# Attention block: the high and low split of the second half of the values moved to unit 3 in the Vector and Pool programs

A Trainium2 kernel in raw Bass, reviewed for correctness before it was run.

## The reference

~~~python
import numpy as np
import jax
import jax.numpy as jnp
def _softmax(x, axis=-1):
    return jax.nn.softmax(x, axis=axis)
def _gelu(x):
    return jax.nn.gelu(x, approximate=True)
def _silu(x):
    return jax.nn.silu(x)
def _sigmoid(x):
    return jax.nn.sigmoid(x)
def _layernorm(x, axis=-1, eps=1e-05):
    m = jnp.mean(x, axis=axis, keepdims=True)
    v = jnp.var(x, axis=axis, keepdims=True)
    return (x - m) / jnp.sqrt(v + eps)
def _scatter_add(tgt, idx, src, axis=0):
    return tgt.at[idx].add(src)
def _segment_sum(src, seg, n):
    return jax.ops.segment_sum(src, seg, n)
kernel_name = 'mk_cond_seq_d2_seqx_r4_6e86b5'
def setup_inputs(seed: int=0):
    np.random.seed(seed)
    _w = jnp.asarray
    def _rec_inputs():
        import jax
        import jax.numpy as jnp
        _rk = jax.random.key(seed)
        x = 7.22e-05 + 1 * jax.random.normal(jax.random.fold_in(_rk, 1), (128, 64, 256), jnp.float32)
        _lenS = 64 - jax.random.randint(jax.random.fold_in(_rk, 7), (128,), 0, max(1, 64 // 4) + 1, jnp.int32)
        _lenS2 = 64 - jax.random.randint(jax.random.fold_in(_rk, 8), (128,), 0, max(1, 64 // 4) + 1, jnp.int32)
        cond_1024 = 0.00782532 + 1.00527 * jax.random.normal(jax.random.fold_in(_rk, 11), (128, 256), jnp.float32)
        _validS = jnp.arange(64)[None, :] < _lenS[:, None]
        _validS2 = jnp.arange(64)[None, :] < _lenS2[:, None]
        _causal = jnp.tril(jnp.ones((64, 64), dtype=bool))
        mask_BxS_bk1 = jnp.broadcast_to(_validS[:, :], (128, 64))
        return (x, cond_1024, mask_BxS_bk1)
    x, cond_1024, mask_BxS_bk1 = _rec_inputs()
    def _L0_cond_setup():
        import jax, jax.numpy as jnp
        import numpy as np
        B, N, C = (8, 256, 256)
        H = 16
        HD = C // H
        MLP = 4 * C
        EPS = 1e-06
        def _layernorm(x):
            mu = jnp.mean(x, axis=-1, keepdims=True)
            var = jnp.mean((x - mu) ** 2, axis=-1, keepdims=True)
            return (x - mu) * jax.lax.rsqrt(var + EPS)
        def _modulate(x, shift, scale):
            return x * (1.0 + scale[:, None, :]) + shift[:, None, :]
        def _attention(x, padding_mask, qkv_w, qkv_b, proj_w, proj_b):
            b, n, cdim = x.shape
            qkv = x @ qkv_w.T + qkv_b
            qkv = qkv.reshape(b, n, 3, H, HD).transpose(2, 0, 3, 1, 4)
            q, k, v = (qkv[0], qkv[1], qkv[2])
            scale = HD ** (-0.5)
            attn = jnp.einsum('bhnd,bhmd->bhnm', q, k) * scale
            mask = padding_mask[:, None, :] & padding_mask[:, :, None]
            attn = jnp.where(mask[:, None, :, :], attn, -1000000000.0)
            attn = jax.nn.softmax(attn, axis=-1)
            out = jnp.einsum('bhnm,bhmd->bhnd', attn, v)
            out = out.transpose(0, 2, 1, 3).reshape(b, n, cdim)
            return out @ proj_w.T + proj_b
        key = jax.random.key(seed)
        ks = jax.random.split(key, 12)
        x = jax.random.normal(ks[0], (B, N, C), dtype=jnp.float32)
        c = jax.random.normal(ks[1], (B, C), dtype=jnp.float32)
        lengths = jax.random.randint(ks[2], (B,), N // 2, N + 1)
        padding_mask = jnp.arange(N)[None, :] < lengths[:, None]
        s = 0.02
        qkv_w = jax.random.normal(ks[3], (3 * C, C), dtype=jnp.float32) * s
        qkv_b = jnp.zeros((3 * C,), dtype=jnp.float32)
        proj_w = jax.random.normal(ks[4], (C, C), dtype=jnp.float32) * s
        proj_b = jnp.zeros((C,), dtype=jnp.float32)
        fc1_w = jax.random.normal(ks[5], (MLP, C), dtype=jnp.float32) * s
        fc1_b = jnp.zeros((MLP,), dtype=jnp.float32)
        fc2_w = jax.random.normal(ks[6], (C, MLP), dtype=jnp.float32) * s
        fc2_b = jnp.zeros((C,), dtype=jnp.float32)
        ada_w = jax.random.normal(ks[7], (6 * C, C), dtype=jnp.float32) * s
        ada_b = jnp.zeros((6 * C,), dtype=jnp.float32)
        return {'x': x, 'c': c, 'padding_mask': padding_mask, 'qkv_w': qkv_w, 'qkv_b': qkv_b, 'proj_w': proj_w, 'proj_b': proj_b, 'fc1_w': fc1_w, 'fc1_b': fc1_b, 'fc2_w': fc2_w, 'fc2_b': fc2_b, 'ada_w': ada_w, 'ada_b': ada_b}
    _L0_cond_all = _L0_cond_setup()
    _L0_cond_in = {k: v for k, v in _L0_cond_all.items() if k in ('qkv_w', 'qkv_b', 'proj_w', 'proj_b', 'fc1_w', 'fc1_b', 'fc2_w', 'fc2_b', 'ada_w', 'ada_b')}
    del _L0_cond_all
    def _L1_cond_setup():
        import jax, jax.numpy as jnp
        import numpy as np
        D = 256
        H = 16
        HD = 4 * D
        B, T = (4, 256)
        EPS = 1e-05
        def _layernorm(x, g, b):
            mu = jnp.mean(x, axis=-1, keepdims=True)
            var = jnp.mean(jnp.square(x - mu), axis=-1, keepdims=True)
            return (x - mu) * jax.lax.rsqrt(var + EPS) * g + b
        def _attention(x, Wqkv, Wproj, bproj):
            b, t, c = x.shape
            hd = c // H
            qkv = (x @ Wqkv).reshape(b, t, 3, H, hd).transpose(2, 0, 3, 1, 4)
            q, k, v = (qkv[0], qkv[1], qkv[2])
            scale = hd ** (-0.5)
            scores = jnp.einsum('bhqd,bhkd->bhqk', q, k) * scale
            causal = jnp.tril(jnp.ones((t, t), bool))
            scores = jnp.where(causal, scores, -jnp.inf)
            attn = jax.nn.softmax(scores, axis=-1)
            out = jnp.einsum('bhqk,bhkd->bhqd', attn, v)
            out = out.transpose(0, 2, 1, 3).reshape(b, t, c)
            return out @ Wproj + bproj
        key = jax.random.key(seed)
        ks = jax.random.split(key, 12)
        s = 0.02
        return {'x': jax.random.normal(ks[0], (B, T, D), jnp.float32), 'condition': jax.random.normal(ks[1], (B, D), jnp.float32), 'Wqkv': jax.random.normal(ks[2], (D, 3 * D), jnp.float32) * s, 'Wproj': jax.random.normal(ks[3], (D, D), jnp.float32) * s, 'bproj': jnp.zeros((D,), jnp.float32), 'W1': jax.random.normal(ks[4], (D, HD), jnp.float32) * s, 'b1': jnp.zeros((HD,), jnp.float32), 'W2': jax.random.normal(ks[5], (HD, D), jnp.float32) * s, 'b2': jnp.zeros((D,), jnp.float32), 'g1': jnp.ones((D,), jnp.float32), 'be1': jnp.zeros((D,), jnp.float32), 'g2': jnp.ones((D,), jnp.float32), 'be2': jnp.zeros((D,), jnp.float32), 'Wada': jax.random.normal(ks[6], (D, 6 * D), jnp.float32) * s, 'bada': jax.random.normal(ks[7], (6 * D,), jnp.float32) * s}
    _L1_cond_all = _L1_cond_setup()
    _L1_cond_in = {k: v for k, v in _L1_cond_all.items() if k in ('Wqkv', 'Wproj', 'bproj', 'W1', 'b1', 'W2', 'b2', 'g1', 'be1', 'g2', 'be2', 'Wada', 'bada')}
    del _L1_cond_all
    return {'x': x, 'cond_1024': cond_1024, 'mask_BxS_bk1': mask_BxS_bk1, 'L0_cond_qkv_w': _L0_cond_in['qkv_w'], 'L0_cond_qkv_b': _L0_cond_in['qkv_b'], 'L0_cond_proj_w': _L0_cond_in['proj_w'], 'L0_cond_proj_b': _L0_cond_in['proj_b'], 'L0_cond_fc1_w': _L0_cond_in['fc1_w'], 'L0_cond_fc1_b': _L0_cond_in['fc1_b'], 'L0_cond_fc2_w': _L0_cond_in['fc2_w'], 'L0_cond_fc2_b': _L0_cond_in['fc2_b'], 'L0_cond_ada_w': _L0_cond_in['ada_w'], 'L0_cond_ada_b': _L0_cond_in['ada_b'], 'L1_cond_Wqkv': _L1_cond_in['Wqkv'], 'L1_cond_Wproj': _L1_cond_in['Wproj'], 'L1_cond_bproj': _L1_cond_in['bproj'], 'L1_cond_W1': _L1_cond_in['W1'], 'L1_cond_b1': _L1_cond_in['b1'], 'L1_cond_W2': _L1_cond_in['W2'], 'L1_cond_b2': _L1_cond_in['b2'], 'L1_cond_g1': _L1_cond_in['g1'], 'L1_cond_be1': _L1_cond_in['be1'], 'L1_cond_g2': _L1_cond_in['g2'], 'L1_cond_be2': _L1_cond_in['be2'], 'L1_cond_Wada': _L1_cond_in['Wada'], 'L1_cond_bada': _L1_cond_in['bada']}
def reference(x, cond_1024, mask_BxS_bk1, L0_cond_qkv_w, L0_cond_qkv_b, L0_cond_proj_w, L0_cond_proj_b, L0_cond_fc1_w, L0_cond_fc1_b, L0_cond_fc2_w, L0_cond_fc2_b, L0_cond_ada_w, L0_cond_ada_b, L1_cond_Wqkv, L1_cond_Wproj, L1_cond_bproj, L1_cond_W1, L1_cond_b1, L1_cond_W2, L1_cond_b2, L1_cond_g1, L1_cond_be1, L1_cond_g2, L1_cond_be2, L1_cond_Wada, L1_cond_bada):
    import jax
    import jax.numpy as jnp
    def _L0_cond_ref(x, c, padding_mask, qkv_w, qkv_b, proj_w, proj_b, fc1_w, fc1_b, fc2_w, fc2_b, ada_w, ada_b):
        import jax, jax.numpy as jnp
        import numpy as np
        B, N, C = (8, 256, 256)
        H = 16
        HD = C // H
        MLP = 4 * C
        EPS = 1e-06
        def _layernorm(x):
            mu = jnp.mean(x, axis=-1, keepdims=True)
            var = jnp.mean((x - mu) ** 2, axis=-1, keepdims=True)
            return (x - mu) * jax.lax.rsqrt(var + EPS)
        def _modulate(x, shift, scale):
            return x * (1.0 + scale[:, None, :]) + shift[:, None, :]
        def _attention(x, padding_mask, qkv_w, qkv_b, proj_w, proj_b):
            b, n, cdim = x.shape
            qkv = x @ qkv_w.T + qkv_b
            qkv = qkv.reshape(b, n, 3, H, HD).transpose(2, 0, 3, 1, 4)
            q, k, v = (qkv[0], qkv[1], qkv[2])
            scale = HD ** (-0.5)
            attn = jnp.einsum('bhnd,bhmd->bhnm', q, k) * scale
            mask = padding_mask[:, None, :] & padding_mask[:, :, None]
            attn = jnp.where(mask[:, None, :, :], attn, -1000000000.0)
            attn = jax.nn.softmax(attn, axis=-1)
            out = jnp.einsum('bhnm,bhmd->bhnd', attn, v)
            out = out.transpose(0, 2, 1, 3).reshape(b, n, cdim)
            return out @ proj_w.T + proj_b
        mod = jax.nn.silu(c) @ ada_w.T + ada_b
        shift_msa, scale_msa, gate_msa, shift_mlp, scale_mlp, gate_mlp = jnp.split(mod, 6, axis=1)
        h = _modulate(_layernorm(x), shift_msa, scale_msa)
        x = x + gate_msa[:, None, :] * _attention(h, padding_mask, qkv_w, qkv_b, proj_w, proj_b)
        h = _modulate(_layernorm(x), shift_mlp, scale_mlp)
        h = jax.nn.gelu(h @ fc1_w.T + fc1_b, approximate=True) @ fc2_w.T + fc2_b
        x = x + gate_mlp[:, None, :] * h
        return x
    def _L1_cond_ref(x, condition, Wqkv, Wproj, bproj, W1, b1, W2, b2, g1, be1, g2, be2, Wada, bada):
        import jax, jax.numpy as jnp
        import numpy as np
        D = 256
        H = 16
        HD = 4 * D
        B, T = (4, 256)
        EPS = 1e-05
        def _layernorm(x, g, b):
            mu = jnp.mean(x, axis=-1, keepdims=True)
            var = jnp.mean(jnp.square(x - mu), axis=-1, keepdims=True)
            return (x - mu) * jax.lax.rsqrt(var + EPS) * g + b
        def _attention(x, Wqkv, Wproj, bproj):
            b, t, c = x.shape
            hd = c // H
            qkv = (x @ Wqkv).reshape(b, t, 3, H, hd).transpose(2, 0, 3, 1, 4)
            q, k, v = (qkv[0], qkv[1], qkv[2])
            scale = hd ** (-0.5)
            scores = jnp.einsum('bhqd,bhkd->bhqk', q, k) * scale
            causal = jnp.tril(jnp.ones((t, t), bool))
            scores = jnp.where(causal, scores, -jnp.inf)
            attn = jax.nn.softmax(scores, axis=-1)
            out = jnp.einsum('bhqk,bhkd->bhqd', attn, v)
            out = out.transpose(0, 2, 1, 3).reshape(b, t, c)
            return out @ Wproj + bproj
        mod = jax.nn.silu(condition) @ Wada + bada
        sh_a, sc_a, gt_a, sh_m, sc_m, gt_m = jnp.split(mod, 6, axis=1)
        xn = _layernorm(x, g1, be1)
        xm = xn * (1.0 + sc_a[:, None, :]) + sh_a[:, None, :]
        x = x + gt_a[:, None, :] * _attention(xm, Wqkv, Wproj, bproj)
        xn = _layernorm(x, g2, be2)
        xm = xn * (1.0 + sc_m[:, None, :]) + sh_m[:, None, :]
        h = jax.nn.gelu(xm @ W1 + b1, approximate=False)
        x = x + gt_m[:, None, :] * (h @ W2 + b2)
        return x
    x = _L0_cond_ref(x, cond_1024, mask_BxS_bk1, L0_cond_qkv_w, L0_cond_qkv_b, L0_cond_proj_w, L0_cond_proj_b, L0_cond_fc1_w, L0_cond_fc1_b, L0_cond_fc2_w, L0_cond_fc2_b, L0_cond_ada_w, L0_cond_ada_b)
    x = _L1_cond_ref(x, cond_1024, L1_cond_Wqkv, L1_cond_Wproj, L1_cond_bproj, L1_cond_W1, L1_cond_b1, L1_cond_W2, L1_cond_b2, L1_cond_g1, L1_cond_be1, L1_cond_g2, L1_cond_be2, L1_cond_Wada, L1_cond_bada)
    return x
_drawn_inputs = setup_inputs
def setup_inputs(seed=0):
    import zlib
    import numpy as np
    out = dict(_drawn_inputs(seed))
    spreads = {'L0_cond_qkv_b': (0.0, 0.8),
     'L0_cond_proj_b': (0.0, 0.334),
     'L0_cond_fc1_b': (0.0, 0.8),
     'L0_cond_fc2_b': (0.0, 0.367),
     'L0_cond_ada_b': (0.0, 0.394),
     'L1_cond_bproj': (0.0, 1.081),
     'L1_cond_b1': (0.0, 2.0),
     'L1_cond_b2': (0.0, 1.131),
     'L1_cond_g1': (1.0, 0.6),
     'L1_cond_be1': (0.0, 0.8),
     'L1_cond_g2': (1.0, 0.6),
     'L1_cond_be2': (0.0, 2.0)}
    factors = {'L0_cond_qkv_w': 8.0,
     'L0_cond_proj_w': 6.464,
     'L1_cond_Wqkv': 7.895,
     'L1_cond_Wproj': 7.741,
     'L1_cond_bada': 8.0,
     'L1_cond_W1': 3.363}
    for name, (base, spread) in spreads.items():
        noise = np.random.default_rng([zlib.crc32(name.encode()), seed]).standard_normal(out[name].shape)
        drawn = base * np.exp(spread * noise) if base else spread * noise
        out[name] = jnp.asarray(drawn.astype(out[name].dtype))
    for name, factor in factors.items():
        out[name] = (out[name] * factor).astype(out[name].dtype)
    return out
~~~

## The kernel before

This version passed the check below.

Parts that the change does not touch are left out, as marked.

~~~python
from contextlib import ExitStack
import concourse.bass as bass
from concourse import mybir
ALU = mybir.AluOpType
ACT = mybir.ActivationFunctionType
AX = mybir.AxisListType
F32 = mybir.dt.float32
F16 = mybir.dt.float16
BF16 = mybir.dt.bfloat16
U8 = mybir.dt.uint8
P = 128
SEQS, SEQ, D = 128, 64, 256
HEADS, HD, MLP = 16, 16, 1024
KD = D // P
JM = MLP // P
TILES = SEQS * SEQ // P
TG = 4
GROUPS = TILES // TG
GT = TG * P
GS = GT // SEQ
PAIRS = HEADS // 2
HP = PAIRS // 2
UG = 2 * TG
SLOT = 2 * HD
MASK_ROW = 3 * SLOT
VC = 2 * HD + 1
SM_SCALE = float(HD) ** -0.5
BIG = 60000.0
NEG = -1.0e30
PROJ_SCALE, MLP_SCALE = 8.0, 64.0
EPS = (1e-6, 1e-5)
VEC = {}
# ... lines 33 to 37 left out
NVEC = _rows
SHIFT, SCALE, GATE = 0, 2, 4
HALF = 6
def per_sequence(ap, count):
    return ap.unsqueeze(2).to_broadcast([P, count, SEQ])
class Memory:
    def __init__(self, nc, ctx):
        def sb(name, shape, dt):
            return ctx.enter_context(nc.sbuf_tensor(name, shape, dt))
# ... lines 47 to 82 left out
        self.psum = ctx.enter_context(nc.psum_tensor("psum", [P, 8, 512], F32))
        self.kb_dram = nc.dram_tensor("key_bias_rows", [SEQS, SEQ], F16, kind="Internal").ap()
# ... lines 85 to 87 left out
def prepare_constants(nc, m, a, s_raw, tag):
    with ExitStack() as ctx:
        def sb(name, shape, dt):
            return ctx.enter_context(nc.sbuf_tensor(name + tag, shape, dt))
        def sem(name):
            return ctx.enter_context(nc.semaphore(name + tag))
        NW = 2 * HALF * P
# ... lines 95 to 106 left out
        LO_ROW = 32
        stats = m.on[:, :, :, :, :].rearrange("p a b c d -> p (a b c d)")[:, 0:TILES * 6] \
            .rearrange("p (t s) -> p t s", s=6)
        QT = TILES // 4
# ... lines 111 to 134 left out
        N_FIRST = KD * 3 * D
        N_T = KD * 2 * HALF // 4
# ... lines 137 to 368 left out
class SplitWeights:
# ... lines 370 to 381 left out
    def loaded(self, eng, c):
        if c == 0:
            eng.wait_ge(*self.s_first)
        elif c == self.n_first:
            eng.wait_ge(*self.s_second)
    def part(self, half):
# ... lines 388 to 391 left out
    def block_of(self, col):
        n = self.n_first
        if self.attn and col < n:
            k, b = divmod(col // P, 3 * D // P)
            c0 = b * D + k * P
        elif self.attn:
            par, ob = divmod((col - n) // P, KD)
            c0 = n + (ob * 2 + par) * P
        elif col < n:
            k, b = divmod(col // P, JM)
            c0 = b * D + k * P
# ... lines 403 to 450 left out
def attention(nc, m, a, layer, s_next_raw, tag):
    masked = layer == 0
    with ExitStack() as ctx:
        def sem(name):
            return ctx.enter_context(nc.semaphore(name + tag))
# ... lines 456 to 460 left out
        NQ, NK = PAIRS * 2 * GT, PAIRS * GT
# ... lines 462 to 475 left out
        S_BANK, T_BANK, O_BANK, W_BANK = (0, 1), 2, (4, 7), (3, 5, 6)
        ROWS = MASK_ROW + 1 if masked else MASK_ROW
# ... lines 478 to 511 left out
        N_QD = 3 * HP * 16
        N_KD = (3 * HP + (1 if masked else 0)) * 16
        FILL = ((("V0", 0),), (("K1", 1),), (("O1", -1), ("V1", 0)), (("Y0", -1), ("X0", 2), ("X1", 2)),
                (("Y1", -1),), (("B0", -1), ("B1", -1)), (("Q0", 2), ("O0", 0)), (("Q1", 2), ("K0", 2)))
        OFFSET = dict(use for slot in FILL for use in slot)
        LEAD = [(name, 0) for name in ("X0", "X1", "Q0", "Q1", "K0", "K1")] + \
               [(name, 1) for name in ("X0", "X1", "Q0", "Q1", "K0")]
        TAIL = [(name, GROUPS - 1) for name in ("O1", "Y0", "Y1", "B0", "B1")]
        def fills(s, u):
            has = {-1: not s.first, 0: True, 1: s.has_next, 2: s.has_next2}
            return [(name, s.g + off) for name, off in FILL[u] if has[off]]
        def work_order(s):
            return [use for u in range(UG) for use in fills(s, u)]
        ALL = [name for slot in FILL for name, _ in slot]
        BANK_OF = {name: n % len(W_BANK) for n, name in enumerate(ALL)}
        PER_GROUP = [list(BANK_OF.values()).count(b) for b in range(len(W_BANK))]
        def constant_step(g):
            return Step(g, g % 2, g == 0, g < GROUPS - 1, g < GROUPS - 2)
        def place(s):
            if s == "lead":
                return LEAD, 0, []
            if s == "tail" or isinstance(s.g, int):
                g = GROUPS if s == "tail" else s.g
                before = LEAD + [use for n in range(g) for use in work_order(constant_step(n))]
                return (TAIL if s == "tail" else work_order(s)), 0, before
            before = LEAD + [use for n in range(2) for use in work_order(constant_step(n))]
            return work_order(s), s.g - 2, before
        def work(s, name):
            order, more, before = place(s)
            names = [use for use, _ in before + order]
            n = len(before) + [use for use, _ in order].index(name)
            b = BANK_OF[name]
            return b, PER_GROUP[b] * more + [BANK_OF[use] for use in names[:n]].count(b)
        def lead_work(name, g):
            n = LEAD.index((name, g))
            return BANK_OF[name], [BANK_OF[use] for use, _ in LEAD[:n]].count(BANK_OF[name])
        def reader(use, g):
            k = int(use[1])
            return {"X": (s_scaled, 2 * g + k + 1), "V": (s_v32, 2 * g + k + 1), "Q": (s_ql, 2 * g + k + 1),
                    "K": (s_kl, 2 * g + k + 1), "O": (s_otl, 2 * g + k + 1), "Y": (s_gate, 2 * g + k + 1),
                    "B": (s_xadd, 2 * g + k + 1)}[use[0]]
        def last_reader(uses, name):
            same = [use for use in uses if BANK_OF[use[0]] == BANK_OF[name]]
            return reader(*same[-1]) if same else None
        def read_before(s, name):
            order, more, before = place(s)
            if not isinstance(more, int):
                before = work_order(Step(s.g - 1, 1 - s.parity, False, True, True))
            n = [use for use, _ in order].index(name)
            return last_reader(before + order[:n], name)
        def ahead(s, u, by):
            if u + by < UG:
                return s.g, u + by, s.parity
            return (s.g + 1, u + by - UG, 1 - s.parity) if s.has_next else None
        def behind(s, u, by):
            if u >= by:
                return s.g, u - by
            return None if s.first else (s.g - 1, u - by + UG)
        @block.sync
        def _(sp):
            def stack(n, parity, scores_read):
                if scores_read is not None:
                    sp.wait_ge(s_scores, scores_read)
                sp.wait_ge(s_qh, 2 * n + 2)
                for slot in (0, 1, 2):
                    if slot == 2:
                        sp.wait_ge(s_ql, 2 * n + 2)
                    for p in range(HP):
                        dst = q_st[parity][slot * SLOT:(slot + 1) * SLOT].rearrange("r (c a) n -> r c a n", c=KD)[:, :, p]
                        sp.dma_start(dst, q_src[slot // 2][p * SLOT:(p + 1) * SLOT]).then_inc(s_qdma, 16)
                sp.wait_ge(s_kh, 2 * n + 2)
                if masked:
                    sp.dma_start(k_st[parity][MASK_ROW:MASK_ROW + 1],
                                 m.kb_dram.rearrange("b s -> (b s)")[bass.ds(n * GT, GT)].unsqueeze(0).unsqueeze(0)
                                 .to_broadcast([1, PAIRS, GT])).then_inc(s_kdma, 16)
                for slot in (0, 2, 1):
                    if slot == 1:
                        sp.wait_ge(s_kl, 2 * n + 2)
                    for p in range(HP):
                        dst = k_st[parity][slot * SLOT:(slot + 1) * SLOT].rearrange("r (c a) n -> r c a n", c=KD)[:, :, p]
                        sp.dma_start(dst, k_src[slot % 2][p * SLOT:(p + 1) * SLOT]).then_inc(s_kdma, 16)
            stack(0, 0, None)
            stack(1, 1, None)
            def body(s):
                if s.has_next2:
                    stack(s.g + 2, s.parity, UG * s.g + UG)
            groups(sp, body)
            sp.wait_ge(s_qdma, N_QD * GROUPS)
            sp.wait_ge(s_kdma, N_KD * GROUPS)
            load_weights(sp, m, a, layer, "mlp", 0, s_next_raw)
        @block.gpsimd
        def _(pool):
            def normalise(n, half):
                if half == 0 and positive(2 * n):
                    pool.wait_ge(s_hth, 2 * n)
                    pool.wait_ge(s_htl, 2 * n)
                tiles = bass.ds(TG * n + 2 * half, 2)
                out = xh[:, 2 * half:2 * half + 2, :]
                pool.tensor_tensor(out, m.x[:, tiles, :], m.moments[:, tiles, 0:1].to_broadcast([P, 2, D]),
                                   ALU.subtract).then_inc(s_centred, 1)
                pool.wait_ge(s_centred, 2 * n + half - 3)
                pool.tensor_tensor(out, out, m.moments[:, tiles, 1:2].to_broadcast([P, 2, D]),
                                   ALU.mult).then_inc(s_xh, 1)
            def shift(n):
                for k in range(KD):
                    pool.wait_ge(s_scaled, 2 * n + k + 1)
                    v = t1[:, k, :].rearrange("p (s q) -> p s q", q=SEQ)
                    pool.tensor_tensor(v, v, per_sequence(mod[:, SHIFT + k, bass.ds(GS * n, GS)], GS),
                                       ALU.add).then_inc(s_shift, 1)
            def modulated_lo(n, parity):
                for k in range(KD):
                    pool.wait_ge(s_hth, 2 * n + k + 1)
                    pool.tensor_tensor(m.ht[:, parity, 1, k, :], t1[:, k, :], m.ht[:, parity, 0, k, :],
                                       ALU.subtract).then_inc(s_htl, 1)
            def probs_lo(s, u):
                n = UG * s.g + u
                pool.wait_ge(s_th, n + 1)
                if positive(n - 3):
                    pool.wait_ge(s_out, n - 3)
                pool.tensor_tensor(pt[u % 4][:, 1, :], pt32[:, u % 2, :], pt[u % 4][:, 0, :],
                                   ALU.subtract).then_inc(s_tl, 1)
            def v_lo(n, h):
                pool.wait_ge(s_vh, 2 * n + h + 1)
                if positive(UG * n + 4 * h - 4):
                    pool.wait_ge(s_out, UG * n + 4 * h - 4)
                pool.tensor_tensor(value_columns(h, 1), v32[:, h], value_columns(h, 0), ALU.subtract).then_inc(s_vl, 1)
            def body(s):
                for u in range(UG):
                    if u == 4 and s.has_next2:
                        shift(s.g + 2)
                    probs_lo(s, u)
                    if u == 4 and s.has_next2:
                        modulated_lo(s.g + 2, s.parity)
                    if u < 2 and s.has_next2:
                        normalise(s.g + 2, u)
                    for name, g in fills(s, u):
                        if name[0] == "V":
                            v_lo(g, int(name[1]))
            groups(pool, body)
        @block.scalar
        def _(act):
            def full(w):
                b, n = w
                act.wait_ge(s_wfull[b], n + 1)
                return m.psum[:, W_BANK[b], :]
            def modulated_hi(n, parity):
                for k in range(KD):
                    act.wait_ge(s_shift, 2 * n + k + 1)
                    act.activation(m.ht[:, parity, 0, k, :], t1[:, k, :], ACT.Copy).then_inc(s_hth, 1)
            def q_hi(n, w, c):
                if positive(N_QD * n) and c == 0:
                    act.wait_ge(s_qdma, N_QD * n)
                ps = full(w).rearrange("p (s q) -> p s q", q=SEQ)
                v = q_src[0][:, c, :].rearrange("p (s a q) -> p s a q", a=2, q=SEQ)
                for par in range(2):
                    last = act.activation(v[:, :, par, :], ps, ACT.Copy, scale=m.parmask[:, par:par + 1])
                last.then_inc(s_qh, 1)
            def k_hi(n, w, c):
                if positive(N_KD * n) and c == 0:
                    act.wait_ge(s_kdma, N_KD * n)
                act.activation(k_src[0][:, c, :], full(w), ACT.Identity,
                               bias=m.vcol("qkv_b", 2 + c) if masked else 0.0).then_inc(s_kh, 1)
            def v_copy(n, w, h):
                if positive(2 * n - 1 + h):
                    act.wait_ge(s_vl, 2 * n - 1 + h)
                ps = full(w).rearrange("p (t a c) -> p t a c", t=2, a=PAIRS)
                v = v32[:, h].rearrange("p t (a s) c -> p t a s c", s=2)
                for ab in range(2):
                    r = slice(ab * SEQ, (ab + 1) * SEQ)
                    last = act.activation(v[r, :, :, ab, :], ps[r], ACT.Copy)
                last.then_inc(s_v32, 1)
            def exp(g, u, parity):
                if masked and u == 0:
                    act.wait_ge(s_qs, g + 1)
                act.wait_ge(s_sub, UG * g + u + 1)
                p = m.scores[:, u % 2, :]
                if not masked:
                    act.activation(p, p, ACT.Exp, scale=SM_SCALE).then_inc(s_prob, 1)
                    return
                v = p.rearrange("p (a s k) -> p a s k", a=HP, s=2)
                for ab in range(2):
                    seq = 2 * (u // 2) + ab
                    last = act.activation(v[:, :, ab, :], v[:, :, ab, :], ACT.Exp,
                                          scale=m.gscale[:, parity, seq:seq + 1])
                last.then_inc(s_prob, 1)
            def probs_copy(s, u):
                n = UG * s.g + u
                act.wait_ge(s_tfull, n + 1)
                if positive(n - 1):
                    act.wait_ge(s_tl, n - 1)
                act.activation(pt32[:, u % 2, :], m.psum[:, T_BANK, :], ACT.Copy).then_inc(s_t32, 1)
            def probs_hi(s, u):
                n = UG * s.g + u
                act.wait_ge(s_t32, n + 1)
                if positive(n - 3):
                    act.wait_ge(s_out, n - 3)
                act.activation(pt[u % 4][:, 0, :], pt32[:, u % 2, :], ACT.Copy).then_inc(s_th, 1)
            def heads_hi(w, tt):
                ps = full(w).rearrange("p (s a q) -> p a s q", a=2, q=SEQ)
                o = m.ot[:, 0, :, tt * 2 * P:(tt + 1) * 2 * P].rearrange("p a (s q) -> p a s q", q=SEQ)
                act.activation(o, ps, ACT.Copy).then_inc(s_oth, 1)
            for g in range(2):
                modulated_hi(g, g)
                if g == 1:
                    exp(0, 0, 0)
                for c in range(KD):
                    q_hi(g, lead_work(f"Q{c}", g), c)
                for c in range(KD - g):
                    k_hi(g, lead_work(f"K{c}", g), c)
            act.wait_ge(s_zero, 1)
            def body(s):
                for u in range(UG):
                    probs_copy(s, u)
                    unit = ahead(s, u, 1)
                    if unit:
                        exp(*unit)
                    probs_hi(s, u)
                    if u == 4 and s.has_next2:
                        modulated_hi(s.g + 2, s.parity)
                    for name, g in fills(s, u):
                        w = work(s, name)
                        k = int(name[1])
                        if name[0] == "V":
                            v_copy(g, w, k)
                        elif name[0] == "Q":
                            q_hi(g, w, k)
                        elif name[0] == "K":
                            k_hi(g, w, k)
                        elif name[0] == "O":
                            heads_hi(w, k)
            groups(act, body)
            heads_hi(work("tail", "O1"), 1)
        @block.tensor
        def _(pe):
            def take(w, read):
                if read is not None:
                    pe.wait_ge(*read)
                return m.psum[:, W_BANK[w[0]], :], s_wfull[w[0]]
            def split_product(out, weights, acts, last_pass=True):
                terms = [(wh, ah) for (wh, wl), (ah, al) in zip(weights, acts)]
                terms += [(wh, al) for (wh, wl), (ah, al) in zip(weights, acts)]
                terms += [(wl, ah) for (wh, wl), (ah, al) in zip(weights, acts)]
                for n, (w, x) in enumerate(terms):
                    last = pe.matmul(out, w, x, start=(n == 0), stop=(last_pass and n == len(terms) - 1))
                return last
            def xhat_t(n, k, bank):
                if k == 0:
                    pe.wait_ge(s_xh, 2 * n + 2)
                b, full = bank
                for t in range(TG):
                    last = pe.transpose(b[:, t * P:(t + 1) * P], xh[:, t, k * P:(k + 1) * P], m.identf[:, :])
# ... lines 763 to 857 left out
            def fill(name, g, parity, bank):
                k = int(name[1])
                if name[0] == "X":
                    xhat_t(g, k, bank)
                elif name[0] in "QK":
                    project(g, parity, name[0], k, bank)
                elif name[0] == "V":
                    values(k, parity, bank)
                elif name[0] == "O":
                    heads_t(g, k, bank)
                elif name[0] == "Y":
                    proj(g, k, bank)
                else:
# ... lines 871 to 893 left out
        def _(dve):
# ... lines 895 to 907 left out
                    dve.tensor_copy(m.gscale[:, parity, :], m.qscale[:, bass.ds(GS * n, GS)]).then_inc(s_qs, 1)
            def q_lo(n, w, c):
                ps = full(w).rearrange("p (s q) -> p s q", q=SEQ)
                if positive(N_QD * n) and c == 0:
                    dve.wait_ge(s_qdma, N_QD * n)
                dve.wait_ge(s_qh, 2 * n + c + 1)
                hi = q_src[0][:, c, :].rearrange("p (s a q) -> p s a q", a=2, q=SEQ)
                lo = q_src[1][:, c, :].rearrange("p (s a q) -> p s a q", a=2, q=SEQ)
                for par in range(2):
                    last = dve.scalar_tensor_tensor(out=lo[:, :, par, :], in0=ps, scalar=m.parmask[:, par:par + 1],
                                                    in1=hi[:, :, par, :], op0=ALU.mult, op1=ALU.subtract)
                last.then_inc(s_ql, 1)
            def k_lo(n, w, c):
                ps = full(w)
                if positive(N_KD * n) and c == 0:
                    dve.wait_ge(s_kdma, N_KD * n)
                dve.wait_ge(s_kh, 2 * n + c + 1)
                hi, lo = k_src[0][:, c, :], k_src[1][:, c, :]
                if masked:
                    last = dve.scalar_tensor_tensor(out=lo, in0=ps, scalar=m.vcol("qkv_b", 2 + c), in1=hi,
                                                    op0=ALU.add, op1=ALU.subtract)
                else:
                    last = dve.tensor_tensor(lo, ps, hi, ALU.subtract)
                last.then_inc(s_kl, 1)
            def v_hi(n, h):
                dve.wait_ge(s_v32, 2 * n + h + 1)
                if positive(UG * n + 4 * h - 4):
                    dve.wait_ge(s_out, UG * n + 4 * h - 4)
                dve.tensor_copy(value_columns(h, 0), v32[:, h]).then_inc(s_vh, 1)
            def row_max(g, u):
                dve.wait_ge(s_scores, UG * g + u + 1)
                ps = m.psum[:, S_BANK[u % 2], :].rearrange("p (a k) -> p a k", k=SEQ)
                dve.tensor_reduce(m.mx[:, u % 2, :], ps, AX.X, ALU.max).then_inc(s_max, 1)
            def less_max(g, u):
                n = UG * g + u
                dve.wait_ge(s_max, n + 1)
                if positive(n - 1):
                    dve.wait_ge(s_tfull, n - 1)
                ps = m.psum[:, S_BANK[u % 2], :].rearrange("p (a k) -> p a k", k=SEQ)
                dve.tensor_tensor(m.scores[:, u % 2, :].rearrange("p (a k) -> p a k", k=SEQ), ps,
                                  m.mx[:, u % 2, :].unsqueeze(2).to_broadcast([P, 2 * HP, SEQ]),
                                  ALU.subtract).then_inc(s_sub, 1)
            def head_outputs(u):
                return m.psum[:, O_BANK[u % 2], 0:HP * 2 * VC].rearrange("p (a s c) -> p a s c", a=HP, s=2), \
                    m.rinv[:, u % 2, :].rearrange("p (a s) -> p a s", s=2)
            def inverse_sums(g, u):
                dve.wait_ge(s_out, UG * g + u + 1)
                ps, r = head_outputs(u)
                dve.reciprocal(r, ps[:, :, :, 2 * HD]).then_inc(s_rinv, 1)
            def norm(g, u):
                dve.wait_ge(s_rinv, UG * g + u + 1)
                ps, r = head_outputs(u)
                t = u // 2
                for par in range(2):
                    rows = slice(par * SEQ, (par + 1) * SEQ)
                    out = m.on[rows, t // 2, t % 2, :, (u % 2) * HP * HD:((u % 2) + 1) * HP * HD] \
                        .rearrange("p s (a d) -> p a s d", a=HP)
                    last = dve.tensor_tensor(out, ps[rows, :, :, par * HD:(par + 1) * HD],
                                             r[rows].unsqueeze(3).to_broadcast([SEQ, HP, 2, HD]), ALU.mult)
                last.then_inc(s_norm, 1)
            def heads_lo(w, g, tt):
                ps = full(w).rearrange("p (s a q) -> p a s q", a=2, q=SEQ)
                dve.wait_ge(s_oth, 2 * g + tt + 1)
                cols = slice(tt * 2 * P, (tt + 1) * 2 * P)
                hi = m.ot[:, 0, :, cols].rearrange("p a (s q) -> p a s q", q=SEQ)
                lo = m.ot[:, 1, :, cols].rearrange("p a (s q) -> p a s q", q=SEQ)
                dve.tensor_tensor(lo, ps, hi, ALU.subtract).then_inc(s_otl, 1)
            def gate(w, g, fo):
                dve.scalar_tensor_tensor(out=y32[:, fo, :].rearrange("p (s q) -> p s q", q=SEQ),
                                         in0=full(w).rearrange("p (s q) -> p s q", q=SEQ),
                                         scalar=m.bias[:, fo:fo + 1],
                                         in1=per_sequence(mod[:, GATE + fo, bass.ds(GS * g, GS)], GS),
                                         op0=ALU.add, op1=ALU.mult).then_inc(s_gate, 1)
            def add(w, g, tt):
                xt = m.x[:, bass.ds(TG * g + 2 * tt, 2), :].rearrange("p t d -> p (t d)")
                dve.tensor_tensor(xt, full(w), xt, ALU.add).then_inc(s_xadd, 1)
            def first_normalise(n):
                if n:
                    dve.wait_ge(s_hth, 2 * n)
                    dve.wait_ge(s_htl, 2 * n)
                for t in range(TG):
                    tile = TG * n + t
                    last = dve.tensor_scalar(xh[:, t, :], m.x[:, tile, :], m.moments[:, tile, 0:1],
                                             m.moments[:, tile, 1:2], ALU.subtract, ALU.mult)
                last.then_inc(s_xh, 2)
            def first_modulation(n):
                for k in range(KD):
                    dve.wait_ge(s_scaled, 2 * n + k + 1)
                    v = t1[:, k, :].rearrange("p (s q) -> p s q", q=SEQ)
                    dve.tensor_tensor(v, v, per_sequence(mod[:, SHIFT + k, GS * n:GS * (n + 1)], GS),
                                      ALU.add).then_inc(s_shift, 1)
                for k in range(KD):
                    dve.wait_ge(s_hth, 2 * n + k + 1)
                    dve.tensor_tensor(m.ht[:, n, 1, k, :], t1[:, k, :], m.ht[:, n, 0, k, :],
                                      ALU.subtract).then_inc(s_htl, 1)
            for g in range(2):
                first_normalise(g)
                if g == 0:
                    dve.memset(m.wm_l[:, :].bitcast(F32), 0.0).then_inc(s_zero, 1)
                scale(g, [lead_work(f"X{k}", g) for k in range(KD)])
                first_modulation(g)
                if g == 1:
                    query_scale(0, 0)
                    for u in range(2):
                        row_max(0, u)
                        less_max(0, u)
                for c in range(KD):
                    q_lo(g, lead_work(f"Q{c}", g), c)
                for c in range(KD - g):
                    k_lo(g, lead_work(f"K{c}", g), c)
            def body(s):
                for u in range(UG):
                    unit = ahead(s, u, 2)
                    done = behind(s, u, 2)
                    if unit:
                        row_max(*unit[:2])
                    if done:
                        inverse_sums(*done)
                    if unit:
                        less_max(*unit[:2])
                    if done:
                        norm(*done)
                    if u == 3 and s.has_next:
                        query_scale(s.g + 1, 1 - s.parity)
                    for name, g in fills(s, u):
                        w = work(s, name)
                        k = int(name[1])
                        if name == "X1":
                            scale(g, [work(s, "X0"), w])
                        elif name[0] == "Q":
                            q_lo(g, w, k)
                        elif name[0] == "K":
                            k_lo(g, w, k)
                        elif name[0] == "V":
                            v_hi(g, k)
                        elif name[0] == "O":
                            heads_lo(w, g, k)
                        elif name[0] == "Y":
                            gate(w, g, k)
                        elif name[0] == "B":
                            add(w, g, k)
            groups(dve, body)
            for u in (UG - 2, UG - 1):
                inverse_sums(GROUPS - 1, u)
                norm(GROUPS - 1, u)
            heads_lo(work("tail", "O1"), GROUPS - 1, 1)
            for fo in range(KD):
                gate(work("tail", f"Y{fo}"), GROUPS - 1, fo)
            for tt in range(2):
                add(work("tail", f"B{tt}"), GROUPS - 1, tt)
def mlp(nc, m, a, layer, out_dram, s_first, s_next_raw, tag):
    with ExitStack() as ctx:
        def sem(name):
            return ctx.enter_context(nc.semaphore(name + tag))
        mod = m.mod[layer]
        sc0, sh0, gt0 = HALF + SCALE, HALF + SHIFT, HALF + GATE
        bias1 = ("fc1_b", "b1")[layer]
        func = (ACT.Gelu_apprx_tanh, ACT.Gelu)[layer]
        w_1 = lambda w, k, b: w[:, k * MLP + b * P:k * MLP + (b + 1) * P]
        w_2 = lambda w, j, fo: w[:, KD * MLP + j * D + fo * P:KD * MLP + j * D + (fo + 1) * P]
        space = m.qk[:, :, :].rearrange("p a n -> p (a n)")
        hid = space[:, 0:2 * JM * GT].rearrange("p (h j n) -> p h j n", h=2, j=JM)
        NG = 3
        act32 = space[:, 2 * JM * GT:2 * JM * GT + NG * 2 * GT].bitcast(F32).rearrange("p (b n) -> p b n", b=NG)
        y32 = m.ysb[:, :].rearrange("p (f n) -> p f n", f=KD)
        xh = m.tmp[:, :].rearrange("p (t d) -> p t d", t=TG)
        t1 = m.tmp[:, :].rearrange("p (k n) -> p k n", k=KD)
        H_BANKS, Y_BANK, W_BANK = 4, (4, 5), (6, 7)
        s_bn = sem("bn_stats_done")
        s_mv = sem("moments_done")
        s_ve = sem("variance_ready")
        s_rstd = sem("rstd_ready")
        s_xh = sem("xhat_ready")
        s_xt = sem("xhat_t_full")
        s_scaled = sem("scaled")
        s_shift = sem("shifted")
        s_hth = sem("modulated_hi")
        s_htl = sem("modulated_lo")
        s_fc1 = sem("fc1_full")
        s_act = sem("gelu_done")
        s_hh = sem("hidden_hi")
        s_hl = sem("hidden_lo")
        s_fc2 = sem("fc2_full")
        s_gate = sem("gated")
        s_back = sem("back_full")
        s_xadd = sem("x_added")
        prepares_next = out_dram is None
        if prepares_next:
            s_nw = sem("next_weights_steps")
            s_nbn = sem("next_bn_stats_done")
            s_nmv = sem("next_moments_done")
            s_nve = sem("next_variance_ready")
            s_nrstd = sem("next_rstd_ready")
        else:
            s_store = sem("stored")
        s_second = sem("second_weights_loaded")
        weights = SplitWeights(m, layer, "mlp", (0, 1, 2, 3), (s_first, 16), (s_second, 16), sem)
        block = ctx.enter_context(nc.Block())
        if out_dram is None:
            @block.sync
            def _(sp):
                load_weights(sp, m, a, layer, "mlp", 1, s_second)
                sp.wait_ge(weights.s_lo, len(weights.chunks))
                for which in range(2):
                    load_weights(sp, m, a, 1, "attn", which, s_next_raw)
        else:
            @block.sync
            def _(sp):
                load_weights(sp, m, a, layer, "mlp", 1, s_second)
                ov = out_dram.rearrange("b s d -> (b s) d").rearrange("(t p) d -> p t d", p=P)
                def store(g):
                    sp.wait_ge(s_xadd, 2 * g + 2)
                    sp.dma_start(ov[:, bass.ds(TG * g, TG), :], m.x[:, bass.ds(TG * g, TG), :]).then_inc(s_store, 16)
                with sp.Fori(0, GROUPS) as g:
                    store(g)
                sp.wait_ge(s_store, 16 * GROUPS)
        @block.gpsimd
        def _(pool):
            def inverse_deviation(n):
                pool.wait_ge(s_ve, n + 1)
                pool.tensor_tensor(m.rstd[:, :], m.ve[:, :], m.half[:, :], ALU.pow).then_inc(s_rstd, 1)
            def shift(n):
                for k in range(KD):
                    pool.wait_ge(s_scaled, 2 * n + k + 1)
                    v = t1[:, k, :].rearrange("p (s q) -> p s q", q=SEQ)
                    pool.tensor_tensor(v, v, per_sequence(mod[:, sh0 + k, bass.ds(GS * n, GS)], GS),
                                       ALU.add).then_inc(s_shift, 1)
            def next_inverse_deviation(n):
                pool.wait_ge(s_nve, n + 1)
                var = m.moments[:, bass.ds(TG * n, TG), 1]
                pool.tensor_tensor(var, var, m.half[:, :], ALU.pow).then_inc(s_nrstd, 1)
            def next_weights(n):
                cols = slice(n * 512, (n + 1) * 512)
                first, second = raw_space(m, 1, "attn")
                n_first = first.shape[-1]
                raw = first[:, cols] if n * 512 < n_first else second[:, n * 512 - n_first:(n + 1) * 512 - n_first]
                pool.wait_ge(s_next_raw, 16 * (1 + HEADS))
                done = [3 * n]
                def step(ins):
                    ins.then_inc(s_nw, 1)
                    done[0] += 1
                    pool.wait_ge(s_nw, done[0])
                step(pool.tensor_scalar(raw, raw, 1.0 if n * 512 < n_first else PROJ_SCALE, None, ALU.mult))
                step(pool.tensor_copy(m.wa_h[:, cols], raw))
                step(pool.tensor_tensor(m.wa_l[:, cols], raw, m.wa_h[:, cols], ALU.subtract))
            inverse_deviation(0)
            shift(0)
            inverse_deviation(1)
            def body(s):
                if s.has_next:
                    shift(s.g + 1)
                if prepares_next and isinstance(s.g, int) and s.g < 2:
                    for n in (2 * s.g, 2 * s.g + 1):
                        next_weights(n)
                if s.has_next2:
# ... lines 1163 to 1191 left out
        def _(pe):
# ... lines 1193 to 1199 left out
            def fc1(s, b):
# ... lines 1201 to 1204 left out
                if positive(n - H_BANKS + 1):
                    pe.wait_ge(s_act, n - H_BANKS + 1)
                elif s.first:
                    pe.wait_ge(weights.s_lo, JM // 2 + b + 1)
                terms = [(w, h, k) for w, h in ((m.wm_h, 0), (m.wm_h, 1), (m.wm_l, 0)) for k in range(KD)]
# ... lines 1210 to 1366 left out
def build(nc, a, out):
    with ExitStack() as ctx:
        m = Memory(nc, ctx)
        s_attn_raw = [ctx.enter_context(nc.semaphore(f"attn{layer}_weights_loaded")) for layer in range(2)]
        s_mlp_raw = [ctx.enter_context(nc.semaphore(f"mlp{layer}_first_weights_loaded")) for layer in range(2)]
# ... lines 1372 to 1375 left out
_INS = ["x", "cond_1024", "mask_BxS_bk1", "L0_cond_qkv_w", "L0_cond_qkv_b", "L0_cond_proj_w", "L0_cond_proj_b",
# ... lines 1377 to 1379 left out
def kernel(**inputs):
# ... lines 1381 to 1385 left out
    for name in _INS:
        v = np.ascontiguousarray(inputs[name])
        arrays[f"in_{name}"] = v
        a[name] = nc.dram_tensor(f"in_{name}", v.shape, mybir.dt.from_np(v.dtype), kind="ExternalInput").ap()
    out = nc.dram_tensor("out_x", (SEQS, SEQ, D), F32, kind="ExternalOutput").ap()
# ... lines 1391 to 1394 left out
~~~

## The change

The values of each group of four tiles are split into a 16-bit high part (`v_hi`, Vector) and a low part (`v_lo`, Pool) before the probability–value products. The second half is needed only from unit 4 on, so its split need not follow its projection in unit 2 directly. The change places it in unit 3: on the Vector engine after `less_max` and before `norm`, and on Pool ahead of `probs_lo`. This keeps it off the path that feeds the next softmax unit.

~~~diff
--- before.py
+++ after.py
@@ -638,8 +638,10 @@
             def body(s):
                 for u in range(UG):
                     if u == 4 and s.has_next2:
                         shift(s.g + 2)
+                    if u == 3:
+                        v_lo(s.g, 1)
                     probs_lo(s, u)
                     if u == 4 and s.has_next2:
                         modulated_lo(s.g + 2, s.parity)
                     if u < 2 and s.has_next2:
@@ -1024,8 +1026,10 @@
                     if done:
                         inverse_sums(*done)
                     if unit:
                         less_max(*unit[:2])
+                    if u == 3:
+                        v_hi(s.g, 1)
                     if done:
                         norm(*done)
                     if u == 3 and s.has_next:
                         query_scale(s.g + 1, 1 - s.parity)
@@ -1037,10 +1041,10 @@
                         elif name[0] == "Q":
                             q_lo(g, w, k)
                         elif name[0] == "K":
                             k_lo(g, w, k)
-                        elif name[0] == "V":
-                            v_hi(g, k)
+                        elif name == "V0":
+                            v_hi(g, 0)
                         elif name[0] == "O":
                             heads_lo(w, g, k)
                         elif name[0] == "Y":
                             gate(w, g, k)
~~~

## The check

The check is the build for the chip, then a run in the instruction-level simulator with its race detector on. The run must end, and the outputs must be finite and agree with the reference within bounds. The ways it can end:

A. it passes
B. a data race: two accesses to the same memory (SBUF, PSUM or DRAM) that nothing orders, a PSUM bank conflict among them
C. a semaphore race: a wait that different increments can meet, or an increment or clear that is not ordered with a wait and can change what the wait sees
D. deadlock or hang: instructions wait on each other for ever, whether the build finds the cycle, the simulator stops, or the run times out
E. NaN or inf turns up in an output or on the way
F. wrong values: finite, but they differ from the reference by more than the check allows
G. a read of memory that was never written or still holds another tile's data, or an access out of bounds
H. the build refuses the kernel: no space, an operand or instruction that the hardware rules do not allow, or a check of the builder such as low-precision accumulation
I. the chip stops the program with an error

## The review, before the run

**Calls per group.** `FILL` lists `("V0", 0)` in unit 0 and `("V1", 0)` in unit 2.

- On Vector the fill branch becomes `elif name == "V0": v_hi(g, 0)`, and the new `if u == 3: v_hi(s.g, 1)` replaces the other half. That is two calls and two `s_vh` increments per group, which matches `2 * n + h + 1`.
- On Pool `v_lo(s.g, 1)` is added at unit 3, but the fill loop still reads `if name[0] == "V": v_lo(g, int(name[1]))`. Half 1 is therefore split at the end of unit 2 and again at the start of unit 3. `s_vl` rises three times per group.

**Who counts `s_vl`.** Scalar's `v_copy` waits for `2 * n - 1 + h`, so the design is two increments per group. The Tensor code is left out of the listing. Its wait before the products should be `2g + 1` for half 0 and `2g + 2` for half 1. After group 0, `s_vl` is 3 instead of 2. In group 1 the half 0 wait is for 3, so it already holds before `v_lo(1, 0)` runs. From then on 3g ≥ 2g+1, so this wait never holds Tensor back.

**Does something else order half 0?**

- The products of unit 0 also need `s_tl >= 8g + 1`, from `probs_lo(s, 0)`. Pool issues that before `normalise(s.g + 2, 0)` and before the fill `v_lo(g, 0)`, so it does not cover the write.
- Transposing unit 1 needs `probs_copy` of unit 0, which waits only for `s_tl >= 8g - 1`. Scores of unit 3 need an old `s_sub`.
- Of the `probs_copy` waits, only that of unit 3 is for `8g + 2`, that is `probs_lo(1)`, the first `s_tl` increment after `v_lo(g, 0)`. Vector reads the unit 0 output at unit 2 (`behind(s, u, 2)`), so the product comes earlier than that.

Tensor's read of `value_columns(0, 1)` is therefore unordered against Pool's write. If Tensor relies on `s_vl` to cover `v_hi` as well, the high columns lose their order too. Pool has two `normalise` operations between `probs_lo` and `v_lo` in unit 0, so the window is wide.

**Half 1.** Both copies precede `probs_lo(s, 4)` on Pool. The `s_tl >= 8g + 5` needed by unit 4's products then covers them, given in-order completion on one engine. The two writes of `value_columns(1, 1)` are consecutive Pool instructions with no wait on `s_vl` between them. The values are identical, but a strict detector could report that pair in group 0.

**Deadlock.** Pool now waits in unit 2 for `s_vh >= 2g + 2`, which Vector supplies in unit 3. Before that, Vector needs `s_scores >= 8g + 6`, `s_out >= 8g + 2`, `s_tfull >= 8g + 4` and `s_v32 >= 2g + 2`. Transposing unit 3 needs `probs_copy(2)`, hence `s_tl >= 8g + 1`, which Pool gave in unit 0. Output of unit 1 needs `probs_lo(1)`, already done. Nothing needs `probs_lo(3)`, so no cycle appears.

**Reuse of `v32`.** The early `v_copy` wait is harmless. `probs_copy` of group n, unit 0 waits for `s_tl >= 8n - 1`, which is `probs_lo(n-1, 6)`, after both reads of the old half 1.

**Overwriting value columns.** Both `v_hi` and `v_lo` still wait for `s_out >= UG * n + 4 * h - 4`, which is safe. The next `v_hi(n+1, 1)` waits for all outputs of group n, which follow the second `v_lo`.

**W banks.** The reader of a V fill is `s_v32` from Scalar, which does not move.

**Shapes, dtypes, space and numerics of each operation.** Unchanged. `s_vl` ends at 48 over 16 groups, and only Pool increments it, in program order, so no two engines compete to meet a wait.

**Values if the race went unreported.** Group g could use group g−1's low columns, and perhaps its high ones. That would be finite but wrong.

The place to trust least is Pool's unchanged fill branch beside the new call at unit 3.

A 4%, B 77%, C 6%, D 5%, E 1%, F 5%, G 1%, H 1%, I 0%.

Forecast: B

## The result

The version failed with a data race.

~~~text
RaceCondition: Single-core race (core 0)
WRITE(values) without proper synchronization with prior op WRITE(values) which is Pool instruction #30, but this WRITE is only synchronized with Pool instructions through #27.
Prior Instruction I-780 :  PL TensorTensor wait:S[values_hi_a0]>=2 out=[dt.float16@values_set+2640:[[4224, 128], [1056, 2], [33, 16], [1, 32]]] in=[dt.float32@mlp_w_lo_set+1024:[[2048, 128], [1, 1024]], dt.float16@values_set+2112:[[4224, 128], [1056, 2], [33, 16], [1, 32]]] op=AluOpType.subtract  update:S[values_lo_a0]++1
Current Instruction I-782 :  PL TensorTensor wait:S[values_hi_a0]>=2 out=[dt.float16@values_set+2640:[[4224, 128], [1056, 2], [33, 16], [1, 32]]] in=[dt.float32@mlp_w_lo_set+1024:[[2048, 128], [1, 1024]], dt.float16@values_set+2112:[[4224, 128], [1056, 2], [33, 16], [1, 32]]] op=AluOpType.subtract  update:S[values_lo_a0]++1
~~~

## The repair

A later version passed the same check. Against the failing version:

~~~diff
--- before.py
+++ after.py
@@ -641,20 +641,20 @@
                         shift(s.g + 2)
                     if u == 3:
                         v_lo(s.g, 1)
                     probs_lo(s, u)
                     if u == 4 and s.has_next2:
                         modulated_lo(s.g + 2, s.parity)
                     if u < 2 and s.has_next2:
                         normalise(s.g + 2, u)
                     for name, g in fills(s, u):
-                        if name[0] == "V":
-                            v_lo(g, int(name[1]))
+                        if name == "V0":
+                            v_lo(g, 0)
             groups(pool, body)
         @block.scalar
         def _(act):
             def full(w):
                 b, n = w
                 act.wait_ge(s_wfull[b], n + 1)
                 return m.psum[:, W_BANK[b], :]
             def modulated_hi(n, parity):
                 for k in range(KD):
~~~

## Why

**The fault.** The change adds a second split of half 1 on Pool without removing the first.

- The fill branch still reads `if name[0] == "V":` and calls `v_lo(g, int(name[1]))`. `FILL` lists `("V1", 0)` in unit 2, so this branch splits half 1 at the end of unit 2.
- The new lines `if u == 3:` and `v_lo(s.g, 1)` split the same half again at the start of unit 3.

On Vector the branch was narrowed to `elif name == "V0":`, so only Pool does the work twice.

**How the message comes about.** Both instructions wait for `S[values_hi_a0]>=2`. `v_lo` waits for `2 * n + h + 1`, and half 1 gives 2 only when n = 0. The pair therefore belongs to group 0. Both write `values_set+2640` with one access pattern, read the same two inputs and increment `S[values_lo_a0]`. They are one operation emitted twice.

In group 0 the second call adds no wait on the first. Its `s_out` bound is `8*0 + 4*1 - 4 = 0`, so `positive(...)` presumably adds none. Its wait on `s_vh` is an event on Vector that precedes the first write as well. Between the two calls Pool does not wait for the first call's increment of `s_vl`, and the detector does not accept Pool's program order as synchronisation between these two writes.

The number #27 fits a count of Pool's tensor operations. Backwards from the first split of half 1 (#30) come `probs_lo` of unit 2 (#29), the multiply of `normalise(2, 1)` (#28) and its subtract (#27). That multiply waits for `s_centred >= 2*2 + 1 - 3 = 2`, which covers the second subtract and nothing later. This assumes that separate waits are not numbered, which the message does not say.

**The repair.** It replaces the branch by `if name == "V0":` and `v_lo(g, 0)`. Pool then splits half 1 only in the call at unit 3, so the unordered second write no longer exists. `s_vl` also returns from three increments per group to two, the count on which `v_copy` is built through `2 * n - 1 + h`. This removes the cause and does not just silence the detector.

The repair leaves these lines alone, and the repaired version passes with them: `v_lo(s.g, 1)` at unit 3, `v_hi(s.g, 1)` between `less_max` and `norm`, and the narrowed Vector branch. Moving the split to unit 3 was not the fault.

**What is not settled.** The surplus on `s_vl` could hurt separately. If Tensor waits for `2g + 1` before using half 0, that wait is already met at 3 when group 1 starts, and the low columns of group 0 could be read. The Tensor lines that would decide this are not printed, and the run reported only the pair in group 0, so this second race is not run. Nor does the failing run show that the version would have ended without a hang.

## On a chip

The reported pair alone should do no harm: by the code both writes store the same values from the same inputs, and the Trainium skill's page "GPSIMD Engine Reference" says each core works on its own 16 partitions, so no core depends on another's write. The extra increment of `s_vl` could let Tensor read old low columns and give finite wrong values, but that depends on Tensor waits that are not printed and was not run.

## The review in hindsight

The letter was right, and the cause was found by counting calls per engine: "Half 1 is therefore split at the end of unit 2 and again at the start of unit 3." The review also named the reported pair and its group: "The two writes of value_columns(1, 1) are consecutive Pool instructions with no wait on s_vl between them."

The ranking was the weak point. The main argument was the Tensor read in group 1, which rests on waits not printed, while the pair that can be proved from the printed lines was offered only as something "a strict detector could report". The pair also comes in the group before, so it was the likelier first report.

The printed code showed that Pool's program order is not relied on. `normalise` puts `pool.wait_ge(s_centred, 2 * n + half - 3)` between two Pool operations on the same buffer. That does not touch the review's "given in-order completion on one engine", which concerns another engine's wait on a later Pool increment; the message's "through #27" suggests that the detector lets such a wait cover the earlier Pool instructions. The pair is also unordered by either of `v_lo`'s waits in later groups, not in group 0 alone.

## What to carry to other kernels

When a step is moved in a kernel written as one program per engine, count its calls per trip on every engine, and check that the old call site is gone wherever a new one was added. Outside the Tensor engine, a repeated write is a race for the detector even on one engine and with identical values, unless a wait or an explicit drain covers the first write. Count the semaphore too: one extra increment per trip puts the count ahead of what later waits were written for.
